# A change to a kernel

A Trainium2 kernel in Tile for eight cores. Each change is traced through the code before it is run; then its result is given, and at the end why.

## The inputs

From the reference program:

~~~python
kernel_name = 'mk_vit_tower_d1_tok_img768_r4_859951'
~~~

The reference program's inputs, by name, type and shape, before any split over the cores:

~~~text
x: bfloat16 [16, 3, 112, 112]
L0_tok_conv_w: bfloat16 [192, 3, 16, 16]
L0_tok_conv_b: bfloat16 [192]
L0_tok_pos_table: bfloat16 [1024, 192]
L0_attn_W_Q: bfloat16 [12, 192, 64]
L0_attn_b_Q: bfloat16 [12, 64]
L0_attn_W_K: bfloat16 [12, 192, 64]
L0_attn_b_K: bfloat16 [12, 64]
L0_attn_W_V: bfloat16 [12, 192, 64]
L0_attn_b_V: bfloat16 [12, 64]
L0_attn_W_O: bfloat16 [12, 64, 192]
L0_attn_b_O: bfloat16 [192]
L0_ffn_gate_w: bfloat16 [8, 192]
L0_ffn_w13: bfloat16 [8, 1024, 192]
L0_ffn_w2: bfloat16 [8, 192, 512]
L0_ffn_norm_w: bfloat16 [8, 192]
~~~

## The kernel

This version passes the check below.

~~~python
import numpy as np
import ml_dtypes
import concourse.bass as bass
from concourse import mybir
F32 = mybir.dt.float32
BF16 = mybir.dt.bfloat16
ALU = mybir.AluOpType
ACTF = mybir.ActivationFunctionType
AX = mybir.AxisListType
G8 = [list(range(8))]
NEG = -100000.0
CAP = 245.0
EPS_LN = 1e-5
EPS_RMS = 1e-6
C_MS, C_TRI, C_VAL = 0, 49, 177
C_N = 178
def input_shard_spec():
    r = ("core_a", "core_b", "hbm")
    return {
        "x": (r, None, None, None),
        "L0_ffn_w13": (r, None, None),
        "L0_ffn_w2": (r, None, None),
        "L0_ffn_norm_w": (r, None),
    }
def _consts():
    c = np.zeros((128, C_N), np.float32)
    valid = np.zeros(128, bool)
    order = np.full(128, -1)
    for b in range(2):
        for t in range(49):
            valid[64 * b + t] = True
            order[64 * b + t] = 49 * b + t
    for b in range(2):
        for a in range(64):
            for k in range(49):
                c[64 * b + a, C_MS + k] = 0.0 if (k <= a or a >= 49) else NEG
    for t1 in range(128):
        for t in range(128):
            if valid[t1] and valid[t] and order[t1] < order[t]:
                c[t1, C_TRI + t] = 1.0
    c[:, C_VAL] = valid
    return c.astype(ml_dtypes.bfloat16)
def _sel():
    c = np.zeros((7, 7, 128), np.float32)
    for jj, j in enumerate([0, 2, 4, 6, 1, 3, 5]):
        for i in range(7):
            for b in range(2):
                c[jj, i, 64 * b + 7 * i + j] = 1.0
    return c.reshape(7, -1).astype(ml_dtypes.bfloat16)
def kernel(tc, ins, outs):
    nc = tc.nc
    out = outs[0]
    cst_d = nc.inline_tensor(_consts(), name="kconsts")
    id_d = nc.inline_tensor(np.eye(128, dtype=np.float32).astype(ml_dtypes.bfloat16), name="kident")
    sel_d = nc.inline_tensor(_sel(), name="ksel")
    rt = np.zeros((8, 8), np.float32)
    for p in range(8):
        rt[p, :p] = 1.0
    rank_d = nc.inline_tensor(rt.astype(ml_dtypes.bfloat16), name="krank")
    ET = mybir.EngineType
    with tc.tile_pool(name="sb", bufs=1) as sb, tc.tile_pool(
        name="ps", bufs=1, space=bass.MemoryType.PSUM
    ) as ps, tc.manual_schedule(engines={ET.PE, ET.DVE, ET.Activation, ET.SP}):
        def bank(i, shape, dt, name):
            return ps.tile(shape, dt, name=name, tag="b%d" % i)
        X = sb.tile([84, 8, 7, 16], BF16, name="X")
        X2 = sb.tile([84, 7, 8, 16], BF16, name="X2")
        cwn = sb.tile([96, 2, 768], BF16, name="cwn")
        identt = sb.tile([128, 128], BF16, name="identt")
        selt = sb.tile([7, 7, 128], BF16, name="selt")
        cst = sb.tile([128, C_N], BF16, name="cst")
        w13n = sb.tile([128, 8, 192], BF16, name="w13n")
        w2n = sb.tile([96, 2, 512], BF16, name="w2n")
        nwn = sb.tile([1, 192], BF16, name="nwn")
        posn = sb.tile([7, 7, 192], BF16, name="posn")
        cbn = sb.tile([1, 192], BF16, name="cbn")
        wq = [sb.tile([97, 2, 768], BF16, name="wq%d" % i) for i in range(3)]
        wo = sb.tile([128, 6, 192], BF16, name="wo")
        bo = sb.tile([1, 192], BF16, name="bo")
        gwn = sb.tile([8, 192], BF16, name="gwn")
        rankrow = sb.tile([1, 8], BF16, name="rankrow")
        def load_w(eng, i, c):
            W = ins["L0_attn_W_" + "QKV"[i]]
            eng.dma_start(
                out=wq[i][0:96, c, :].rearrange("p (h m) -> p h m", h=12),
                in_=W[:, 96 * c:96 * c + 96, :].rearrange("h d m -> d h m"),
            )
        def load_b(eng, i):
            eng.dma_start(
                out=wq[i][96:97, 1, :],
                in_=ins["L0_attn_b_" + "QKV"[i]][:, :].rearrange("(o h) m -> o (h m)", o=1),
            )
        nc.sync.dma_start(
            out=X[:].rearrange("p a b c -> p (a b c)"),
            in_=ins["x"][:, :, :, :].rearrange("b c (i y) w -> (b c i) (y w)", i=14),
        )
        nc.sync.dma_start(out=identt[:], in_=id_d[:, :])
        pv = ins["L0_tok_pos_table"][:, :]
        for jp, (j0, nj) in enumerate(((0, 4), (4, 3))):
            for ip, (i0, ni) in enumerate(((0, 4), (1, 3))):
                src = bass.AP(
                    tensor=pv.tensor,
                    offset=pv.offset + (ip * 4 * 32 + jp * 4) * 192,
                    ap=[[9 * 192, nj], [9 * 32 * 192, ni], [1, 192]],
                )
                (nc.sync, nc.gpsimd)[jp].dma_start(out=posn[j0:j0 + nj, i0:7:2, :], in_=src)
        nc.scalar.dma_start(
            out=cwn[:],
            in_=ins["L0_tok_conv_w"][:, :, :, :].rearrange("(c p) i a b -> p c (i a b)", c=2),
        )
        nc.scalar.preload_act_table(ACTF.Exp)
        nc.scalar.dma_start(out=selt[:].rearrange("a b c -> a (b c)"), in_=sel_d[:, :])
        nc.scalar.dma_start(out=cbn[:], in_=ins["L0_tok_conv_b"][:].unsqueeze(0))
        nc.sync.dma_start(out=nwn[:], in_=ins["L0_ffn_norm_w"][:, :])
        nc.sync.dma_start(
            out=w13n[:], in_=ins["L0_ffn_w13"][0, :, :].rearrange("(p c) d -> p c d", c=8)
        )
        nc.sync.dma_start(
            out=w2n[:], in_=ins["L0_ffn_w2"][0, :, :].rearrange("(c p) h -> p c h", p=96)
        )
        load_w(nc.sync, 0, 0)
        load_w(nc.sync, 0, 1)
        load_w(nc.sync, 1, 0)
        load_w(nc.sync, 1, 1)
        load_b(nc.gpsimd, 0)
        load_b(nc.gpsimd, 1)
        nc.gpsimd.dma_start(out=cst[:], in_=cst_d[:, :])
        load_b(nc.gpsimd, 2)
        nc.gpsimd.dma_start(out=gwn[:], in_=ins["L0_ffn_gate_w"][:, :])
        nc.gpsimd.dma_start(out=bo[:], in_=ins["L0_attn_b_O"][:].unsqueeze(0))
        load_w(nc.sync, 2, 0)
        load_w(nc.sync, 2, 1)
        nc.sync.dma_start(
            out=wo[:],
            in_=ins["L0_attn_W_O"][:, :, :].rearrange("(p two) m d -> (two m) p d", two=2),
        )
        pid = nc.sync.partition_id()
        nc.sync.dma_start(out=rankrow[:], in_=rank_d[bass.ds(pid, 1), :])
        ident = identt[:]
        ones = sb.tile([128, 128], BF16, name="ones")
        mhalf = sb.tile([128, 1], F32, name="mhalf")
        phalf = sb.tile([128, 1], F32, name="phalf")
        pT = [sb.tile([128, 3, 128], BF16, name="pT%d" % i) for i in range(2)]
        xTh = sb.tile([97, 2, 113], BF16, name="xTh")
        xTl = sb.tile([96, 2, 113], BF16, name="xTl")
        identf = sb.tile([128, 128], F32, name="identf")
        identc = identf[:].rearrange("p (b t) -> p b t", b=2)[:, :, 0:49]
        diag = sb.tile([128, 2, 49], F32, name="diag")
        hc = sb.tile([128, 192], F32, name="hc")
        zTf = sb.tile([96, 2, 128], F32, name="zTf")
        zTh = sb.tile([128, 6, 128], BF16, name="zTh")
        zTl = sb.tile([128, 6, 128], BF16, name="zTl")
        Pf = sb.tile([128, 12, 64], F32, name="Pf")
        V = sb.tile([128, 2, 6, 64], F32, name="V")
        act = [sb.tile([128, 4, 128], BF16, name="act%d" % i) for i in range(2)]
        nc.vector.memset(ones[:], 1.0)
        for t in pT:
            nc.vector.memset(t[:], 0.0)
        nc.vector.memset(xTh[:], 0.0)
        nc.vector.memset(xTl[:], 0.0)
        nc.vector.memset(xTh[96:97, :, :], 1.0)
        nc.vector.memset(mhalf[:], -0.5)
        nc.vector.memset(phalf[:], 0.5)
        nc.gpsimd.memset(Pf[:], 0.0)
        nc.gpsimd.memset(zTh[:], 0.0)
        nc.gpsimd.memset(zTl[:], 0.0)
        nc.gpsimd.memset(zTf[:], 0.0)
        for a in act:
            nc.gpsimd.memset(a[:], 0.0)
        ndum = [0]
        def warm(bk, n, cols=512):
            t = bank(bk, [128, 512], F32, "dm%d" % ndum[0])
            ndum[0] += 1
            for _ in range(n):
                nc.tensor.matmul(
                    t[:, 0:cols], ones[:], ones[:, 0:1].to_broadcast([128, cols]),
                    start=True, stop=True,
                    skip_group_check=True,
                )
        warm(7, 7)
        Xv = X[:].rearrange("p y j x -> p j y x")
        nc.vector.tensor_copy(X2[:], Xv)
        nc.vector.tensor_copy(identf[:], ident)
        xp = bank(2, [128, 7, 84], BF16, "xp")
        for j in range(7):
            nc.tensor.transpose(
                xp[:, j, :], X2[:, j, :, :].rearrange("p y x -> p (y x)"), ident[0:84, 0:84]
            )
        wTs = sb.tile([128, 6, 192], BF16, name="wTs")
        ct = [bank(0, [128, 3, 192], BF16, "cwT0"), bank(1, [128, 3, 192], BF16, "cwT1")]
        for kk in range(6):
            for c in range(2):
                nc.tensor.transpose(
                    ct[kk // 3][:, kk % 3, 96 * c:96 * c + 96],
                    cwn[:, c, 128 * kk:128 * kk + 128],
                    ident[0:96, 0:96],
                )
        for hf, cp in ((0, nc.vector.tensor_copy), (1, nc.scalar.copy)):
            for b in range(2):
                src = xp[:].rearrange("p j (b c i h) -> p b h c i j", b=2, c=3, h=2)[:, b, hf]
                dst = pT[hf][:, :, 64 * b:64 * b + 49].rearrange("p c (i j) -> p c i j", j=7)
                cp(dst, src)
        nc.vector.tensor_copy(wTs[:, 0:3, :], ct[0][:])
        nc.scalar.copy(wTs[:, 3:6, :], ct[1][:])
        nws = sb.tile([96, 2], F32, name="nws")
        mine13 = sb.tile([96, 2, 1024], BF16, name="mine13")
        mine2 = sb.tile([128, 4, 192], BF16, name="mine2")
        every13 = sb.tile([96, 8, 2, 1024], BF16, name="every13")
        every2 = sb.tile([128, 8, 4, 192], BF16, name="every2")
        nwp = bank(7, [96, 2], F32, "nwp")
        for c in range(2):
            nc.tensor.matmul(
                nwp[:, c:c + 1], nwn[0:1, 96 * c:96 * c + 96], ones[0:1, 0:1], start=True, stop=True
            )
        w13T = [bank(5 + c, [96, 8, 128], BF16, "w13T%d" % c) for c in range(2)]
        def tr13(c):
            for k in range(8):
                nc.tensor.transpose(w13T[c][:, k, :], w13n[:, k, 96 * c:96 * c + 96], ident)
        def evac13(c):
            src = w13T[c][:].rearrange("p k (g q) -> p g k q", g=2)
            dst = mine13[:, c, :].rearrange("p (g k q) -> p g k q", g=2, k=8)
            return dst, src
        nc.vector.tensor_copy(nws[:], nwp[:])
        warm(7, 1)
        hp = bank(3, [128, 192], F32, "hp")
        nc.tensor.matmul(hp[:], ones[0:1, :], cbn[:], start=True, stop=False)
        for i in range(7):
            nc.tensor.matmul(hp[:], selt[:, i, :], posn[:, i, :], start=False, stop=False)
        for k in range(6):
            nc.tensor.matmul(
                hp[:], pT[k % 2][:, k // 2, :], wTs[:, k, :], start=False, stop=(k == 5)
            )
        tr13(0)
        tr13(1)
        h = sb.tile([128, 192], F32, name="h")
        st = sb.tile([128, 6], F32, name="st")
        mv = sb.tile([128, 2], F32, name="mv")
        rstd = sb.tile([128, 1], F32, name="rstd")
        nc.vector.bn_stats(st[:], hp[:])
        nc.vector.bn_aggr(mv[:], st[:])
        nc.vector.tensor_scalar_add(rstd[:], mv[:, 1:2], EPS_LN)
        nc.gpsimd.tensor_tensor(rstd[:], rstd[:], mhalf[:], ALU.pow)
        nc.vector.tensor_scalar(hc[:], hp[:], mv[:, 0:1], None, ALU.subtract)
        nc.vector.tensor_scalar(diag[:], identc, rstd[:], None, ALU.mult)
        d13, s13 = evac13(1)
        nc.vector.tensor_scalar_mul(d13, s13, nws[:, 1:2])
        nc.scalar.copy(h[:], hp[:])
        t2 = bank(2, [128, 4, 192], BF16, "w2T")
        for k in range(4):
            for c2 in range(2):
                for c in range(2):
                    nc.tensor.transpose(
                        t2[64 * c2:64 * c2 + 64, k, 96 * c:96 * c + 96],
                        w2n[:, c, 2 * k + c2:512:8], ident[0:96, 0:96],
                    )
        xTp = bank(7, [96, 2, 98], F32, "xTp")
        for c in range(2):
            nc.tensor.matmul(
                xTp[:, c, :], hc[:, 96 * c:96 * c + 96],
                diag[:].rearrange("p b t -> p (b t)"), start=True, stop=True,
            )
        warm(4, 1)
        nc.scalar.copy(xTh[0:96, :, 0:98], xTp[:])
        nc.scalar.copy(mine2[:], t2[:])
        d13, s13 = evac13(0)
        nc.scalar.mul(d13, s13, nws[:, 0:1])
        nc.vector.tensor_tensor(xTl[:, :, 0:98], xTp[:], xTh[0:96, :, 0:98], ALU.subtract)
        xparts = ((xTh, 0, 96), (xTh, 1, 97), (xTl, 0, 96), (xTl, 1, 96))
        qT = sb.tile([128, 6, 98], F32, name="qT")
        kT = sb.tile([128, 6, 98], F32, name="kT")
        for which, dst, banks in ((0, qT, (0, 1)), (1, kT, (2, 4))):
            ts = [bank(banks[half], [128, 3, 98], F32, "qk%d%d" % (which, half)) for half in range(2)]
            for g in range(2):
                for half in range(2):
                    for p3 in range(3):
                        p = 3 * half + p3
                        for i in (2 * g, 2 * g + 1):
                            xs, c, K = xparts[i]
                            nc.tensor.matmul(
                                ts[half][:, p3, :], wq[which][0:K, c, 128 * p:128 * p + 128],
                                xs[0:K, c, 0:98],
                                start=(i == 0 and p3 == 0), stop=(i == 3), skip_group_check=True,
                            )
            d0, d1 = dst[:, 0:3, :], dst[:, 3:6, :]
            if which == 0:
                nc.vector.tensor_scalar_mul(d0, ts[0][:], 0.125)
                nc.scalar.mul(d1, ts[1][:], 0.125)
            else:
                nc.vector.tensor_copy(d0, ts[0][:])
                nc.scalar.copy(d1, ts[1][:])
        maskS = cst[:, C_MS:C_MS + 49].unsqueeze(1).to_broadcast([128, 6, 49])
        negm = sb.tile([128, 2, 6], BF16, name="negm")
        ssum = sb.tile([128, 6, 2], F32, name="ssum")
        rsum = sb.tile([128, 12], F32, name="rsum")
        sc = [bank(3, [128, 6, 49], F32, "sc0"), bank(7, [128, 6, 49], F32, "sc1")]
        for r in range(2):
            nc.tensor.matmul(sc[r][:], ident, maskS, start=True, stop=False, skip_group_check=True)
        warm(6, 1)
        for p in range(6):
            for r in range(2):
                for b in range(2):
                    nc.tensor.matmul(
                        sc[r][64 * b:64 * b + 49, p, :],
                        qT[64 * r:64 * r + 64, p, 49 * b:49 * b + 49],
                        kT[64 * r:64 * r + 64, p, 49 * b:49 * b + 49],
                        start=False, stop=True, skip_group_check=True,
                    )
        for r in range(2):
            nc.vector.tensor_reduce(negm[:, r, :], sc[r][:], axis=AX.X, op=ALU.max, negate=True)
        vb = [bank(b, [128, 6, 64], F32, "v%d" % b) for b in range(2)]
        wv = [wq[2][:, c, :].rearrange("k (p r m) -> k p r m", p=6, r=2) for c in range(2)]
        def vmm(b, i):
            xs, c, K = xparts[i]
            for r in range(2):
                nc.tensor.matmul(
                    vb[b][64 * r:64 * r + 64, :, :], xs[0:K, c, 49 * b:49 * b + 64],
                    wv[c][0:K, :, r, :], start=(i == 0), stop=(i == 3), skip_group_check=True,
                )
        Pv = Pf[:].rearrange("q (p r) k -> q p r k", r=2)
        def fold(r):
            nc.tensor.matmul(
                sc[r][:], ident, negm[:, r, :].unsqueeze(2).to_broadcast([128, 6, 49]),
                start=False, stop=True, skip_group_check=True,
            )
        vmm(0, 0)
        vmm(0, 1)
        fold(0)
        nc.scalar.activation(Pv[:, :, 0, 0:49], sc[0][:], ACTF.Exp)
        vmm(0, 2)
        fold(1)
        nc.scalar.activation(Pv[:, :, 1, 0:49], sc[1][:], ACTF.Exp)
        vmm(0, 3)
        nc.scalar.copy(V[:, 0], vb[0][:])
        for i in range(4):
            vmm(1, i)
        nc.scalar.copy(V[:, 1], vb[1][:])
        at = bank(0, [128, 192], F32, "at")
        nc.tensor.matmul(
            at[:], ones[0:1, :], bo[:], start=True, stop=False, skip_group_check=True
        )
        nc.tensor.matmul(
            at[:], identf[:], h[:], start=False, stop=False, skip_group_check=True
        )
        nc.vector.tensor_reduce(ssum[:, :, 0], Pv[:, :, 0, 0:49], axis=AX.X, op=ALU.add)
        nc.vector.tensor_reduce(ssum[:, :, 1], Pv[:, :, 1, 0:49], axis=AX.X, op=ALU.add)
        nc.vector.reciprocal(rsum[:], ssum[:].rearrange("q p r -> q (p r)"))
        PTp = [bank(2, [128, 3, 128], F32, "PTp0"), bank(4, [128, 3, 128], F32, "PTp1")]
        PT = sb.tile([128, 6, 2, 49], F32, name="PT")
        for j in range(3):
            nc.vector.tensor_tensor(
                Pf[:, 4 * j:4 * j + 4, 0:49], Pf[:, 4 * j:4 * j + 4, 0:49],
                rsum[:, 4 * j:4 * j + 4].unsqueeze(2).to_broadcast([128, 4, 49]), ALU.mult,
            )
            for p in (2 * j, 2 * j + 1):
                nc.tensor.transpose(
                    PTp[p // 3][:, p % 3, :],
                    Pf[:, 2 * p:2 * p + 2, :].rearrange("q a k -> q (a k)"), identf[:],
                )
        for hf, cp in ((0, nc.scalar.copy), (1, nc.vector.tensor_copy)):
            cp(
                PT[:, 3 * hf:3 * hf + 3],
                PTp[hf][:].rearrange("k p (b t) -> k p b t", b=2)[:, :, :, 0:49],
            )
        with tc.collective(
            replica_groups=G8, shared_outs=[every13[:], every2[:]], sems=2, stream="w"
        ) as cc:
            cc.remote_dma_broadcast_einops(
                every13[:].rearrange("p r c h -> p r (c h)"),
                mine13[:].rearrange("p c h -> p (c h)"),
                remote_sem=cc.sems[0], repeat="R p f -> S p R f",
            )
            cc.remote_dma_broadcast_einops(
                every2[:].rearrange("p r c h -> p r (c h)"),
                mine2[:].rearrange("p c h -> p (c h)"),
                remote_sem=cc.sems[1], repeat="R p f -> S p R f",
            )
            cc.wait_inc(cc.sems[0], 16, acquire=[every13[:]])
            cc.wait_inc(cc.sems[1], 16, acquire=[every2[:]])
        zq = [
            [bank(((6, 5), (3, 7))[hf][b], [128, 3, 49], F32, "zq%d%d" % (hf, b)) for b in range(2)]
            for hf in range(2)
        ]
        def zmm(hf, r, b, p3):
            p = 3 * hf + p3
            nc.tensor.matmul(
                zq[hf][b][64 * r:64 * r + 64, p3, :],
                V[64 * r:64 * r + 49, b, p, :], PT[64 * r:64 * r + 49, p, b, :],
                start=(p3 == 0), stop=True, skip_group_check=True,
            )
        for hf in range(2):
            for p3 in range(3):
                zmm(hf, 0, 0, p3)
                zmm(hf, 1, 1, p3)
            for p3 in range(3):
                zmm(hf, 1, 0, p3)
                zmm(hf, 0, 1, p3)
        for hf in range(2):
            for b in range(2):
                zh = zTh[:, 3 * hf:3 * hf + 3, 64 * b:64 * b + 49]
                zl = zTl[:, 3 * hf:3 * hf + 3, 64 * b:64 * b + 49]
                nc.scalar.copy(zh, zq[hf][b][:])
                nc.vector.tensor_tensor(zl, zq[hf][b][:], zh, ALU.subtract)
        for hf in range(2):
            for zz in (zTh, zTl):
                for p in range(3 * hf, 3 * hf + 3):
                    nc.tensor.matmul(
                        at[:], zz[:, p, :], wo[:, p, :], start=False,
                        stop=(zz is zTl and p == 5), skip_group_check=True,
                    )
        gwp = bank(4, [96, 2, 8], BF16, "gwp")
        gwT = sb.tile([96, 2, 8], F32, name="gwT")
        for c in range(2):
            nc.tensor.transpose(gwp[:, c, :], gwn[:, 96 * c:96 * c + 96], ident[0:8, 0:8])
        nc.scalar.preload_act_table(ACTF.Silu)
        warm(2, 6)
        h2 = sb.tile([128, 192], F32, name="h2")
        st2 = sb.tile([128, 6], F32, name="st2")
        mv2 = sb.tile([128, 2], F32, name="mv2")
        va = sb.tile([128, 1], F32, name="va")
        s2 = sb.tile([128, 1], F32, name="s2")
        ve2 = sb.tile([128, 1], F32, name="ve2")
        rve = sb.tile([128, 1], F32, name="rve")
        q2 = sb.tile([128, 1], F32, name="q2")
        invr = sb.tile([128, 1], F32, name="invr")
        zTb = sb.tile([96, 2, 98], BF16, name="zTb")
        nc.vector.bn_stats(st2[:], at[:])
        nc.vector.bn_aggr(mv2[:], st2[:])
        nc.vector.tensor_scalar(
            va[:], mv2[:, 1:2], 1.0 + EPS_RMS / 4, EPS_RMS / 4 * EPS_LN, ALU.mult, ALU.add
        )
        nc.gpsimd.tensor_tensor(s2[:], va[:], mhalf[:], ALU.pow)
        hc2 = sb.tile([128, 192], F32, name="hc2")
        diag2 = sb.tile([128, 2, 49], F32, name="diag2")
        nc.vector.tensor_scalar(hc2[:], at[:], mv2[:, 0:1], None, ALU.subtract)
        nc.vector.tensor_scalar(diag2[:], identc, s2[:], None, ALU.mult)
        nc.scalar.copy(h2[:], at[:])
        nc.scalar.copy(gwT[:], gwp[:])
        nc.vector.tensor_scalar_add(ve2[:], mv2[:, 1:2], EPS_LN)
        nc.vector.reciprocal(rve[:], ve2[:])
        nc.vector.tensor_mul(q2[:], va[:], rve[:])
        nc.gpsimd.tensor_tensor(invr[:], q2[:], phalf[:], ALU.pow)
        z2p = [bank((1, 3)[c], [96, 98], F32, "z2p%d" % c) for c in range(2)]
        for c in range(2):
            nc.tensor.matmul(
                z2p[c][:], hc2[:, 96 * c:96 * c + 96],
                diag2[:].rearrange("p b t -> p (b t)"), start=True, stop=True,
            )
        warm(2, 1)
        nc.vector.tensor_copy(zTb[:, 0, :], z2p[0][:])
        nc.scalar.copy(zTb[:, 1, :], z2p[1][:])
        zTfv = zTf[:].rearrange("p c (b t) -> p c b t", b=2)[:, :, :, 0:49]
        nc.vector.tensor_copy(zTfv[:, 0], z2p[0][:].rearrange("p (b t) -> p b t", b=2))
        nc.scalar.copy(zTfv[:, 1], z2p[1][:].rearrange("p (b t) -> p b t", b=2))
        lg = bank(7, [128, 8], F32, "lg")
        l = sb.tile([128, 8], F32, name="l")
        mx = sb.tile([128, 8], F32, name="mx")
        sel = sb.tile([128, 8], BF16, name="sel")
        cnt = sb.tile([1, 8], BF16, name="cnt")
        cnts = sb.tile([1, 8, 8], BF16, name="cnts")
        nb = sb.tile([128, 1], F32, name="nb")
        th = sb.tile([128, 8], F32, name="th")
        wgt = sb.tile([128, 8], F32, name="wgt")
        lower = sb.tile([1, 8, 128], BF16, name="lower")
        cw = sb.tile([128, 8], F32, name="cw")
        cs = sb.tile([128, 1], F32, name="cs")
        cz = sb.tile([128, 1], F32, name="cz")
        acc = sb.tile([128, 192], F32, name="acc")
        fin = sb.tile([128, 192], BF16, name="fin")
        sgs = [sb.tile([128, 4, 98], BF16, name="sg%d" % i) for i in range(2)]
        g, u, y = {}, {}, {}
        def gmm(e):
            g[e] = bank((2, 3)[e % 2], [128, 4, 98], F32, "g%d" % e)
            gu(e, g[e], 0)
        def umm(e):
            u[e] = bank((4, 5)[e % 2], [128, 4, 98], F32, "u%d" % e)
            gu(e, u[e], 512)
        def gu(e, dst, h0):
            for k in range(4):
                for c in range(2):
                    nc.tensor.matmul(
                        dst[:, k, :], every13[:, e, c, h0 + 128 * k:h0 + 128 * k + 128],
                        zTb[:, c, :], start=(c == 0), stop=(c == 1),
                    )
        def ymm(e, ks=range(4)):
            if 0 in ks:
                y[e] = bank((6, 0, 1, 7)[e % 4], [128, 192], F32, "y%d" % e)
            for k in ks:
                nc.tensor.matmul(
                    y[e][:], act[e % 2][:, k, :], every2[:, e, k, :], start=(k == 0), stop=(k == 3)
                )
        def silu(e):
            nc.scalar.activation(sgs[e % 2][:], g[e][:], ACTF.Silu)
        def mul(e, k0=0, k1=4):
            nc.vector.tensor_mul(
                act[e % 2][:].rearrange("p k (b t) -> p k b t", b=2)[:, k0:k1, :, 0:49],
                sgs[e % 2][:].rearrange("p k (b t) -> p k b t", b=2)[:, k0:k1],
                u[e][:].rearrange("p k (b t) -> p k b t", b=2)[:, k0:k1],
            )
        def comb(e):
            nc.vector.scalar_tensor_tensor(
                (fin if e == 7 else acc)[:], y[e][:], cw[:, e:e + 1], acc[:], ALU.mult, ALU.add
            )
        gmm(0)
        nc.vector.tensor_copy(lower[:], rankrow[:].unsqueeze(2).to_broadcast([1, 8, 128]))
        for c in range(2):
            nc.tensor.matmul(lg[:], zTf[:, c, :], gwT[:, c, :], start=(c == 0), stop=(c == 1))
        silu(0)
        umm(0)
        nc.vector.max(mx[:], lg[:])
        nc.vector.tensor_scalar(sel[:], lg[:], mx[:, 1:2], None, ALU.is_ge)
        cntp = bank(6, [1, 8], F32, "cntp")
        nc.tensor.matmul(cntp[:], cst[:, C_VAL:C_VAL + 1], sel[:], start=True, stop=True)
        nc.vector.tensor_copy(cnt[:], cntp[:])
        with tc.collective(replica_groups=G8, shared_outs=[cnts[:]], sems=1, stream="c") as cc:
            cc.remote_dma_broadcast_einops(
                cnts[:], cnt[:], remote_sem=cc.sems[0], repeat="R p f -> S p R f"
            )
            cc.wait_inc(cc.sems[0], 16, acquire=[cnts[:]])
        mul(0)
        gmm(1)
        silu(1)
        umm(1)
        nc.vector.tensor_scalar_mul(l[:], lg[:], invr[:])
        nc.vector.tensor_scalar(nb[:], mx[:, 0:1], mx[:, 1:2], -0.5, ALU.add, ALU.mult)
        nc.vector.tensor_mul(nb[:], nb[:], invr[:])
        nc.scalar.activation(th[:], l[:], ACTF.Tanh, bias=nb[:])
        ymm(0)
        mul(1)
        gmm(2)
        silu(2)
        umm(2)
        nc.vector.tensor_scalar(wgt[:], th[:], 0.5, 0.5, ALU.mult, ALU.add)
        nc.vector.tensor_mul(wgt[:], wgt[:], sel[:])
        ymm(1)
        mul(2)
        gmm(3)
        silu(3)
        umm(3)
        posp = bank(7, [128, 8], F32, "posp")
        nc.tensor.matmul(posp[:], cst[:, C_TRI:C_TRI + 128], sel[:], start=True, stop=False)
        for r in range(8):
            nc.tensor.matmul(
                posp[:], lower[:, r, :], cnts[:, r, :], start=False, stop=(r == 7)
            )
        ymm(2)
        mul(3)
        nc.vector.scalar_tensor_tensor(
            cw[:], posp[:], CAP - 0.5, wgt[:], ALU.is_lt, ALU.mult
        )
        nc.vector.reduce_sum(cs[:], cw[:], axis=AX.X)
        nc.vector.scalar_tensor_tensor(cz[:], cs[:], invr[:], s2[:], ALU.mult, ALU.mult)
        nc.vector.scalar_tensor_tensor(acc[:], hc2[:], cz[:], h2[:], ALU.mult, ALU.add)
        comb(0)
        gmm(4)
        silu(4)
        umm(4)
        ymm(3)
        mul(4)
        comb(1)
        comb(2)
        for e in range(5, 7):
            gmm(e)
            silu(e)
            umm(e)
            ymm(e - 1)
            mul(e)
            comb(e - 2)
        gmm(7)
        silu(7)
        umm(7)
        ymm(6)
        mul(7, 0, 2)
        ymm(7, (0, 1))
        mul(7, 2, 4)
        ymm(7, (2, 3))
        comb(5)
        comb(6)
        comb(7)
        fall = sb.tile([128, 8, 192], BF16, name="fall")
        with tc.collective(replica_groups=G8, shared_outs=[fall[:]], sems=1, stream="f") as cc:
            cc.remote_dma_broadcast_einops(
                fall[:], fin[:], remote_sem=cc.sems[0], repeat="R p f -> S p R f"
            )
            cc.wait_inc(cc.sems[0], 16, acquire=[fall[:]])
        ov = out[:, :, :].rearrange("(r b) t d -> b t r d", b=2)
        nc.sync.dma_start(out=ov[0], in_=fall[0:49, :, :])
        nc.scalar.dma_start(out=ov[1], in_=fall[64:113, :, :])
~~~

## The check

Each version is built for the chip and then run in the instruction-level simulator with its race detector on. The run must end, and the outputs must be finite and agree with the reference within bounds. A version can fail by a data race, a semaphore race, a deadlock, NaN or inf, wrong values, a read of memory that it has not written, or a refusal by the build. The simulator fills memory that was never written with NaN and refuses most reads of bytes that still belong to an earlier tile. Tile gives a tile its slot at its first write; tiles of one tag take their slots in the order in which the code first writes them, while other ready work may be reordered; a deadlock over slots is found when the kernel is built.

## Change 1, to the kernel above

~~~diff
--- before.py
+++ after.py
@@ -2,6 +2,11 @@
 import ml_dtypes
 import concourse.bass as bass
 from concourse import mybir
+from concourse.libnrt import (
+    PhysicalAddress,
+    get_dma_mask_from_physical,
+    logical_to_physical_core_id,
+)
 F32 = mybir.dt.float32
 BF16 = mybir.dt.bfloat16
 ALU = mybir.AluOpType
@@ -161,8 +166,11 @@
         nc.vector.memset(xTh[96:97, :, :], 1.0)
         nc.vector.memset(mhalf[:], -0.5)
         nc.vector.memset(phalf[:], 0.5)
-        nc.gpsimd.memset(Pf[:], 0.0)
-        nc.gpsimd.memset(zTh[:], 0.0)
+        for t in (Pf, zTh):
+            nc.scalar.activation(
+                t[:].rearrange("p a b -> p (a b)"), ones[:, 0:1].to_broadcast([128, 768]),
+                ACTF.Copy, scale=0.0,
+            )
         nc.gpsimd.memset(zTl[:], 0.0)
         nc.gpsimd.memset(zTf[:], 0.0)
         for a in act:
@@ -253,6 +261,7 @@
                         t2[64 * c2:64 * c2 + 64, k, 96 * c:96 * c + 96],
                         w2n[:, c, 2 * k + c2:512:8], ident[0:96, 0:96],
                     )
+        warm(4, 2)
         xTp = bank(7, [96, 2, 98], F32, "xTp")
         for c in range(2):
             nc.tensor.matmul(
@@ -576,12 +585,28 @@
         comb(5)
         comb(6)
         comb(7)
-        fall = sb.tile([128, 8, 192], BF16, name="fall")
-        with tc.collective(replica_groups=G8, shared_outs=[fall[:]], sems=1, stream="f") as cc:
-            cc.remote_dma_broadcast_einops(
-                fall[:], fin[:], remote_sem=cc.sems[0], repeat="R p f -> S p R f"
-            )
-            cc.wait_inc(cc.sems[0], 16, acquire=[fall[:]])
-        ov = out[:, :, :].rearrange("(r b) t d -> b t r d", b=2)
-        nc.sync.dma_start(out=ov[0], in_=fall[0:49, :, :])
-        nc.scalar.dma_start(out=ov[1], in_=fall[64:113, :, :])
+        obuf = nc.dram_tensor("obuf", [784, 192], BF16)
+        with tc.collective(replica_groups=G8, shared_outs=[obuf[:, :]], sems=1, stream="f") as cc:
+            for arm in tc.SwitchCoreId([ET.Pool], n=256):
+                rank = arm.logical % 8
+                dst = logical_to_physical_core_id(
+                    arm.logical - rank, arm.node_id_4 & 1, trn_type="TRN2"
+                )
+                mask = get_dma_mask_from_physical(arm.pa.phys, dst)
+                engs = [e for e in range(16) if mask >> e & 1]
+                half = len(engs) // 2
+                pa = PhysicalAddress.from_phys(dst)
+                for b in range(2):
+                    row = 98 * rank + 49 * b
+                    cc.remote_dma(
+                        obuf[row:row + 49, :], fin[64 * b:64 * b + 49, :],
+                        remote_sem=cc.sems[0], pid=pa.pnc, routing_id=pa.rid,
+                        dma_engine_mask=sum(1 << e for e in engs[half * b:half * b + half]),
+                    )
+                if rank == 0:
+                    print(engs)
+                    cc.wait_inc(cc.sems[0], 8 * 2 * half, acquire=[obuf[:, :]])
+        nc.sync.dma_start(
+            out=out[:, :, :].rearrange("b t d -> (b t d)").rearrange("(p f) -> p f", p=112),
+            in_=obuf[:, :].rearrange("a d -> (a d)").rearrange("(p f) -> p f", p=112),
+        )
~~~

### Trace

1. Hunks in order.
 - Imports: three names from `concourse.libnrt`.
 - `Pf` and `zTh` lose their Pool memsets. Two ScalarE activations write each as `[128, 768]`, reading `ones[:, 0:1]` broadcast, `scale=0.0`.
 - `warm(4, 2)` is added before `xTp`; it makes one more tile of tag `b4`.
 - The tail loses `fall`, its broadcast, `wait_inc(cc.sems[0], 16, ...)` and two output DMAs. It gains DRAM `obuf` `[784, 192]`, a Pool switch over core ids, two `remote_dma` per core towards the group's rank 0, a wait only under `if rank == 0`, and one SP DMA from `obuf` to `out`.

2. Zero fill. Is every element written with a finite zero? `Pf` is 12·64 = 768 per partition and `zTh` is 6·128 = 768, so both merged views match the broadcast input. `ones` is filled by `nc.vector.memset(ones[:], 1.0)` above, so the value is Copy(1·0) = 0 rather than NaN·0. Both outputs are in SBUF, so the PSUM write-dtype rule does not apply. Broadcast reads are used elsewhere only on TensorE and VectorE inputs, but a zero step is an ordinary element step along the partition.

3. Does the move to ScalarE break a later order? `Pf` is next written by the Exp activations on the same engine, then read by DVE and PE. `zTh` is next written by `nc.scalar.copy(zh, ...)`. Both stand later in the code, and Tile generates the semaphores from the overlapping accesses. The Trainium skill says that Copy-like cheap functions appear in every activation set as filler, so the Exp preload is not disturbed in value. Nothing fails here.

4. `warm(4, 2)`. The tile is `[128, 512]` fp32 = 2048 B, one bank. Earlier users of `b4`: none (the warms before it use bank 7, `hp` bank 3, `w13T` banks 5 and 6, `t2` bank 2). The next user is the tile of `warm(4, 1)`, also written by PE, and then `qk11`. Each dummy matmul has `start=True`, and nothing reads the result. Since `qk11` starts with `i == 0 and p3 == 0`, it clears the bits of the whole bank on all four quadrants. The slot frees when the PE matmuls end, and these wait only for `ones`. No cycle arises.

5. Space. `fall` released 8·192·2 = 3072 B per partition and no SBUF tile is added, so the SBUF demand falls.

6. Row map of the tail. Rank 0, b = 0: row 0, from `fin[0:49]`. Rank 0, b = 1: row 49, from `fin[64:113]`. Rank 3, b = 1: row 98·3 + 49 = 343. Rank 7, b = 1: row 735, ending at 784. The old `ov` put rank r, half b, token t at (2r + b)·49 + t = 98r + 49b + t, which is the same. The flat copy has 784·192 = 150528 = 112·1344 elements. Bounds and order are right, and destinations of different cores are disjoint.

7. Source readiness. `fin` is written by `comb(7)` on DVE before the collective. `remote_dma` names both slices of `fin`, so the data edge is visible. The partition starts 0 and 64 with 49 rows lie inside the 128-row tile.

8. Semaphore count. Does `8 * 2 * half` match what arrives? Each of eight sources sends two DMAs, each with `half` engines in its mask. At one increment per engine the total is Σ 2·half(source). The wait uses `half` of the rank-0 arm, whose source and destination are the same core. If every link gives an equal mask the sum is exact: with four engines, half = 2 and 8·2·2 = 32. If the number of engines in the masks differs by route, the wait could be too high or too low. The body of `get_dma_mask_from_physical` is left out, and `print(engs)` only shows rank 0's list. The count stays open; no finding rests on it.

9. Can one engine's slice stand for another's? `engs[half * b:half * b + half]` gives disjoint sets for b = 0 and b = 1, so the two DMAs do not share a mask bit. One semaphore shared by sixteen DMAs is safe when only the full total is awaited; the Trainium skill, on DMA completion, says an intermediate value does not identify which bytes landed.

10. Who writes `obuf` on each core? Core of rank 0: `dst` is `arm.logical - rank` = itself, and all sixteen blocks of the group go there. Core of rank 3: `dst` is logical − 3, so its own two DMAs write rank 0's `obuf`. No other core targets rank 3, since every arm has the same destination. The same holds for ranks 1, 2 and 4 to 7: no instruction writes their local `obuf`. The removed broadcast, by contrast, filled `fall` on all eight cores, each with its own wait of 16.

11. Is that local `obuf` read? The final `nc.sync.dma_start(out=..., in_=obuf...)` stands outside the switch and outside `if rank == 0`. Cores 1 to 7 therefore copy all 784 rows of DRAM that nothing wrote. They also have no `wait_inc`, though waiting could not help. The bytes are the simulator's NaN fill, and `out` on those cores holds them.

12. Could only rank 0's output count? The earlier version filled the whole `out` on each core. The printed shard spec lists inputs only, and how outputs of several cores are collected is left out. If only the first core is compared, rank 0's map in step 6 is right. The never-written read still executes on seven cores.

13. Weighing. The ScalarE zero fill, the extra warm tile and the row map hold. The equal-mask assumption of step 8 could cause a hang on rank 0 but depends on unseen code. The read in step 11 is certain on every schedule: seven cores read an `obuf` that never receives data. The forecast is a failure by reading unwritten memory, with NaN in the seven outputs as its visible form. The main uncertainty is whether those outputs are examined.

Verdict before the run: it reads memory that it has not written, or goes out of bounds (chance of passing: 38 in 100).

### Result

The version produced NaN or inf.

~~~text
concourse.bass_interp.WorkerFailure: Worker process crashed during simulation: 2 (exit code 1), 3 (exit code 1), 4 (exit code 1), 5 (exit code 1), 6 (exit code 1), 7 (exit code 1), 8 (exit code 1)
Worker 2 raised bass_rust.NonfiniteError: obuf has 150528 nan elements, 100%
(The other workers' errors are in this exception's `raised`, and on stderr.)
~~~

## Why change 1 failed

Another version passed the same check. Against the failing version:

~~~diff
--- before.py
+++ after.py
@@ -52,6 +52,11 @@
             for b in range(2):
                 c[jj, i, 64 * b + 7 * i + j] = 1.0
     return c.reshape(7, -1).astype(ml_dtypes.bfloat16)
+def _route(first, rank, parity):
+    src = logical_to_physical_core_id(first + rank, parity, trn_type="TRN2")
+    dst = logical_to_physical_core_id(first, parity, trn_type="TRN2")
+    mask = get_dma_mask_from_physical(src, dst)
+    return dst, [e for e in range(16) if mask >> e & 1]
 def kernel(tc, ins, outs):
     nc = tc.nc
     out = outs[0]
@@ -589,11 +594,9 @@
         with tc.collective(replica_groups=G8, shared_outs=[obuf[:, :]], sems=1, stream="f") as cc:
             for arm in tc.SwitchCoreId([ET.Pool], n=256):
                 rank = arm.logical % 8
-                dst = logical_to_physical_core_id(
-                    arm.logical - rank, arm.node_id_4 & 1, trn_type="TRN2"
-                )
-                mask = get_dma_mask_from_physical(arm.pa.phys, dst)
-                engs = [e for e in range(16) if mask >> e & 1]
+                first = arm.logical - rank
+                parity = arm.node_id_4 & 1
+                dst, engs = _route(first, rank, parity)
                 half = len(engs) // 2
                 pa = PhysicalAddress.from_phys(dst)
                 for b in range(2):
@@ -604,9 +607,10 @@
                         dma_engine_mask=sum(1 << e for e in engs[half * b:half * b + half]),
                     )
                 if rank == 0:
-                    print(engs)
-                    cc.wait_inc(cc.sems[0], 8 * 2 * half, acquire=[obuf[:, :]])
-        nc.sync.dma_start(
-            out=out[:, :, :].rearrange("b t d -> (b t d)").rearrange("(p f) -> p f", p=112),
-            in_=obuf[:, :].rearrange("a d -> (a d)").rearrange("(p f) -> p f", p=112),
-        )
+                    total = sum(2 * (len(_route(first, r, parity)[1]) // 2) for r in range(8))
+                    cc.wait_inc(cc.sems[0], total, acquire=[obuf[:, :]])
+        with tc.If(pid == 0):
+            nc.sync.dma_start(
+                out=out[:, :, :].rearrange("b t d -> (b t d)").rearrange("(p f) -> p f", p=112),
+                in_=obuf[:, :].rearrange("a d -> (a d)").rearrange("(p f) -> p f", p=112),
+            )
~~~

The cause is a read of DRAM that seven cores never receive. In every arm `dst` comes from `arm.logical - rank`, so all sixteen pushes go into rank 0's `obuf`, and no printed line writes `obuf` on the other seven. The last `nc.sync.dma_start(... in_=obuf ...)` stands outside the switch and outside `if rank == 0`, so each core runs it. The simulator fills unwritten memory with NaN. The message says `obuf has 150528 nan elements, 100%`, and 784 · 192 = 150528, the whole buffer. Seven workers, 2 to 8, crashed; worker 1 is absent and is likely rank 0. Waiting could not help: no bytes come to those cores. Their read does not hang either, since the join of the switch pads their arms up to the count that rank 0's arm announces. The rule comes from the simulator's NaN fill and from the code.

In the repair `with tc.If(pid == 0):` removes the read on seven cores. That cures the read; it does not merely hide it. Their `out` is then not written by that DMA, and the passing version is accepted so, hence core 0's copy evidently suffices.

On a chip only the checker objects to this read: seven cores would copy stale DRAM into outputs that the accepted version leaves unwritten (not run); rank 0's wait is not the same in the two versions.

The trace in hindsight. The forecast named the right fault, which the run recorded as NaN or inf. Steps 10 and 11 decided it: every arm targets rank 0, and the final copy is unconditional. Step 13 is false in "with NaN in the seven outputs as its visible form": the printed error, worker 2's, names `obuf`, 100%, and shows no output; the other six errors are not printed. The end of step 11, that `out` on those cores holds the NaN, is not borne out for the same reason. Step 12's doubt is settled by the passing version, which writes `out` under `pid == 0` alone. Step 8 rested on the left-out mask function and a guessed increment per engine; the result does not settle it. The passing version no longer assumes equal masks: `total` sums each source's own `_route`.

To carry over. When a broadcast to all cores is replaced by pushes to one core, list on which cores the destination is written, and check that each later read of it runs on those cores alone.
